# Embedding lookup, two compressed-interaction layers and a three-layer perceptron

A Trainium2 kernel in raw Bass, and a series of changes to it. Each change is traced through the code, then its result is given.

The kernel embeds 39 ids for each of 512 samples, in four tiles of 128. Small tables are read as one-hot matmuls: the vector engine writes `one_hot` blocks in `match`, the tensor engine multiplies them with three bf16 parts of the table in `look_up`, and `embed` sums the parts; larger tables come by indirect DMA. A loop of 129 steps on every queue but the pool's then runs a software pipeline: products of feature pairs, their split into a high and a low part, layer 1 with a lag of five steps, transposes, layer 2, and the perceptron. Scratch for the lookup is lodged inside buffers that are used later, such as `g`, `xa`, `z`, `w1_sb` and `wt2_sb`. All order between engines comes from counted semaphores, and rings of slots are reused after waits on the reader's count.

## The inputs

The reference program's inputs, by name, type and shape:

~~~text
dense_ctx: float32 [512, 16]
ids: int32 [512, 39]
tbl_0: float32 [125000, 16]
tbl_1: float32 [1000, 16]
tbl_2: float32 [1250, 16]
tbl_3: float32 [12500, 16]
tbl_4: float32 [1250, 16]
tbl_5: float32 [1000, 16]
tbl_6: float32 [125000, 16]
tbl_7: float32 [1250, 16]
tbl_8: float32 [1000, 16]
tbl_9: float32 [1000, 16]
tbl_10: float32 [1000, 16]
tbl_11: float32 [12500, 16]
tbl_12: float32 [125000, 16]
tbl_13: float32 [12500, 16]
tbl_14: float32 [1250, 16]
tbl_15: float32 [125000, 16]
tbl_16: float32 [12500, 16]
tbl_17: float32 [1250, 16]
tbl_18: float32 [1250, 16]
tbl_19: float32 [125000, 16]
tbl_20: float32 [1250, 16]
tbl_21: float32 [1250, 16]
tbl_22: float32 [12500, 16]
tbl_23: float32 [1000, 16]
tbl_24: float32 [12500, 16]
tbl_25: float32 [125000, 16]
tbl_26: float32 [1250, 16]
tbl_27: float32 [125000, 16]
tbl_28: float32 [12500, 16]
tbl_29: float32 [125000, 16]
tbl_30: float32 [125000, 16]
tbl_31: float32 [1250, 16]
tbl_32: float32 [1000, 16]
tbl_33: float32 [125000, 16]
tbl_34: float32 [1000, 16]
tbl_35: float32 [125000, 16]
tbl_36: float32 [12500, 16]
tbl_37: float32 [1250, 16]
tbl_38: float32 [12500, 16]
W_top1: float32 [272, 512]
b_top1: float32 [512]
W_top2: float32 [512, 256]
b_top2: float32 [256]
W_top3: float32 [256, 1]
L0_rec_W0: float32 [1521, 128]
L0_rec_W1: float32 [4992, 128]
~~~

## The kernel

This version passes the check below.

~~~python
from contextlib import ExitStack
import concourse.bass as bass
import concourse.mybir as mybir
import numpy as np
F = 39
D = 16
B = 512
O = 128
P = 128
TILES = B // P
PARTS = 3
PAIRS = F * (F + 1) // 2
BLOCKS = P // F
SHIFTS = F // 2 + 1
PT = -(-SHIFTS // BLOCKS)
ROWS = [F * min(BLOCKS, SHIFTS - BLOCKS * t) for t in range(PT)]
XP = BLOCKS * F
assert SHIFTS * F == PAIRS and F - 1 + SHIFTS - 1 < XP
CH = 512
CB = CH // D
CPT = P // CB
CHUNKS = TILES * CPT
SUBS = CH // P
SB = P // D
GW = F + 1
STEPS = CHUNKS * PT
SPT = CPT * PT
LAG = 5
B_RING = 8
B_LEAD = 5
DIRECT = [[3], [3], [], []]
WHOLE = 2
Z_LAG = 2
Z_RING = Z_LAG + 2
RING = LAG + 2
LOOK_P = 125
LOOK_MAX = 1250
LOOKS = [19, 19, 10, 10]
LOOK_SPLIT = 9
IDS_GROUP = 4
CUTS = [19, 34]
MATCH_RING = [4, 4, 5, 5]
FIRST = 1
MATCH_AT = [[], [], [0, 0, 0, 1, 1, 2, 3, 4], [5, 5, 6, 7, 8, 9, 10, 11, 12, 13]]
LOOK_AT = [[], [], [0, 1, 1, 2, 2, 3, 4, 5], [6, 7, 7, 8, 9, 10, 11, 12, 13, 14]]
REST_COLS = 1
W1_PIECES = 3
W1_FROM = 2
W0_AT = 2
COPY_XI = PT - 1 + LAG
TURN_XI = COPY_XI + 2
REST_XI = TURN_XI + 1
G_AT = [TURN_XI + 4 + 2 * r for r in range(CH // P)]
TURN_A = 1
REST_XT = TURN_A + 1
DIAG_AT = REST_XT + 1
LAST = STEPS - PT + G_AT[-1] + 1
EMBED_AT = [16, SPT + 2]
X_AT = [[], [19, 20, 21, 22], [20, 21, 22, 23], [21, 22, 23, 24]]
S2_AT = SPT - PT + G_AT[-1] + 1
S2_STEPS = [SPT - 2] * (TILES - 2) + [12]
MLP_AT = S2_AT + SPT * (TILES - 2) + 16
HID1, HID2, DC = 512, 256, 16
H1T, H2T = HID1 // P, HID2 // P
CTX_CHUNK = 6
CTX_AT = 9 * PT
CTX_ROWS = 96
XQ = 4
XD = D // XQ
def direct(s):
    return s % PT in DIRECT[s // (CPT * PT)]
SPLITS = [sum(not direct(q) for q in range(s)) for s in range(STEPS)]
DIRECT_STEPS = [s for s in range(STEPS) if direct(s)]
B_IN = [sum(16 * ROWS[q % PT] // F for q in range(s % B_RING, s + 1, B_RING)) for s in range(STEPS)]
def chunk_at(s, offset):
    i, rest = divmod(s - offset, PT)
    return i if rest == 0 and 0 <= i < CHUNKS else None
def build(nc, ids, row_numbers, small_tables, tables, order, dense_t, w0_pair, w0_mirror, w1,
          wt1, bt1, wt2, bt2, wt3, ident16, ident32, out):
    f32, bf16, f32r, i32 = mybir.dt.float32, mybir.dt.bfloat16, mybir.dt.float32r, mybir.dt.int32
    ACT, ALU = mybir.ActivationFunctionType, mybir.AluOpType
    rows_of = [tables[f].shape[0] for f in order]
    small = sum(n <= LOOK_MAX for n in rows_of)
    blocks_of = [n // LOOK_P for n in rows_of[:small]]
    classes = []
    for n in range(small):
        if classes and blocks_of[n] == blocks_of[classes[-1][0]]:
            classes[-1] = (classes[-1][0], n + 1)
        else:
            classes.append((n, n + 1))
    class_blocks = [blocks_of[lo] for lo, hi in classes]
    assert LOOKS[0] == LOOKS[1] == small and LOOKS[2] == LOOKS[3] <= classes[1][1]
    look_banks = [(0, LOOK_SPLIT), (LOOK_SPLIT, small)]
    ids_groups = [[(lo, min(lo + IDS_GROUP, n)) for lo in range(0, n, IDS_GROUP)] for n in LOOKS]
    ids_jobs = [(t, j) for j in range(2) for t in range(2)] + [(t, j) for t in range(2) for j in range(2, len(ids_groups[0]))]
    ids_jobs += [(t, j) for t in range(2, TILES) for j in range(len(ids_groups[t]))]
    ids_done = [4, 2 * len(ids_groups[0]), len(ids_jobs)]
    groups = [list(zip([0] + CUTS, CUTS + [F]))] + [[(0, F)]] * (TILES - 1)
    looks = [(0, *classes[0]), (0, *classes[1]), (2, *classes[0]), (2, classes[1][0], LOOKS[2])]
    look_class = [0, 1, 0, 1]
    look_blocks = [class_blocks[k] for k in look_class]
    first_match = [sum(look_blocks[:j]) for j in range(len(looks) + 1)]
    ctx = ExitStack()
    with ctx:
        def sb(name, shape, dt=f32):
            return ctx.enter_context(nc.sbuf_tensor(name, shape, dt))
        def bank(name):
            return ctx.enter_context(nc.psum_tensor(name, [P, 512], f32))
        def sem(name):
            return ctx.enter_context(nc.semaphore(name))
        ids_sb = sb("ids_sb", [P, TILES, F], i32)
        feat = sb("feat", [P, 2, XP * D])
        ctx_whole = feat[0:CTX_ROWS, 1, F * D:F * D + 2 * B].rearrange("p (j c) -> p j c", j=2)
        xa = sb("xa", [P, 2, P, D])
        xb = sb("xb", [P, B_RING, CH])
        id16 = sb("id16", [P, P], bf16)
        id32 = sb("id32", [P, P])
        z = sb("z", [P, Z_RING, CH])
        z_hi = sb("z_hi", [P, RING, CH], f32r)
        z_lo = sb("z_lo", [P, RING, CH], f32r)
        w0p = sb("w0p", [P, PT, O])
        w0m = sb("w0m", [P, PT, O])
        w0_hi = sb("w0_hi", [P, PT, O], f32r)
        w0_lo = sb("w0_lo", [P, PT, O], f32r)
        xi = sb("xi", [O, CH])
        xit_hi = sb("xit_hi", [P, 2, CH], f32r)
        xit_lo = sb("xit_lo", [P, 2, CH], f32r)
        xt = sb("xt", [P, 2, 2, SUBS, GW], f32r)
        diag = sb("diag", [P, 2, SB, 2, SUBS, GW], f32r)
        g = sb("g", [O, 2, GW, P])
        w1_sb = sb("w1_sb", [O, F, O])
        z1 = sb("z1", [O, B])
        z2 = sb("z2", [O, B])
        dt_sb = sb("dt_sb", [CTX_ROWS, B], f32r)
        whole = [z1, z2]
        wt1_sb = sb("wt1_sb", [P, 2, HID1])
        wt1c_sb = sb("wt1c_sb", [CTX_ROWS, HID1], f32r)
        wt2_sb = sb("wt2_sb", [P, H1T, HID2])
        wt3_sb = sb("wt3_sb", [P, H2T])
        bt1_sb = sb("bt1_sb", [P, H1T])
        bt2_sb = sb("bt2_sb", [P, H2T])
        hidden = g[:, 0, :, :].rearrange("p m b -> p (m b)")
        h1 = hidden[:, 0:H1T * B].rearrange("p (k b) -> p k b", b=B)
        h2 = hidden[:, H1T * B:(H1T + H2T) * B].rearrange("p (k b) -> p k b", b=B)
        y_sb = w0m[0:1, 0:B // O, :].rearrange("p t o -> p (t o)")
        numbers = sb("numbers", [LOOK_P, sum(class_blocks)])
        pad = sb("pad", [P, REST_COLS])
        g_mem = g[:, :, :, :].rearrange("p s m b -> p (s m b)")
        homes = {"g": g_mem, "xa": xa[:, :, :, :].rearrange("p k b d -> p (k b d)"),
                 "w1": w1_sb[:, :, :].rearrange("p m o -> p (m o)"), "z": z[:, :, :].rearrange("p k c -> p (k c)"),
                 "wt1": wt1_sb[:, :, :].rearrange("p k h -> p (k h)"), "wt2": wt2_sb[:, :, :].rearrange("p k h -> p (k h)")}
        taken = {}
        def lodge(home, size):
            at = taken.get(home, 0)
            taken[home] = at + size
            assert at + size <= homes[home].shape[1]
            return homes[home][:, at:at + size]
        table, table_top = [], []
        for (lo, hi), c in zip(classes, class_blocks):
            mem = lodge("g", PARTS * (hi - lo) * c * D)[0:LOOK_P]
            table.append(mem.rearrange("p (k c) -> p k c", k=PARTS))
            table_top.append(mem.bitcast(bf16).rearrange("p (k n c d h) -> p k n c d h", k=PARTS, n=hi - lo, d=D, h=2))
        mem = lodge("g", 2 * TILES * F)
        ids_f = mem.rearrange("p (h c) -> p h c", h=2)
        ids_top = mem.bitcast(bf16).rearrange("p (h t f w) -> p h t f w", h=2, t=TILES, w=2)
        ids16 = [lodge(home, (hi - lo) * P)[0:LOOK_P].bitcast(mybir.dt.int16).rearrange("p (t n b) -> p t n b", t=2, b=P)
                 for home, (t, lo, hi) in zip(("g", "xa", "wt1", "g"), looks)]
        one_hot_mem = [[lodge(home, (looks[k][2] - looks[k][1]) * P) for home in names]
                       for k, names in enumerate((("z", "z", "wt2", "xa"), ("w1", "w1", "w1", "xa")))]
        size = (looks[2][2] - looks[2][1]) * P
        one_hot_mem.append([homes["w1"][:, c * size:(c + 1) * size] for c in range(4)] + [homes["wt2"][:, 0:size]])
        one_hot_mem.append(one_hot_mem[2])
        one_hot = [[mem[0:LOOK_P, 0:(hi - lo) * P].bitcast(bf16).rearrange("p (t n b) -> p t n b", t=2, b=P)
                    for mem in one_hot_mem[k]] for k, (t, lo, hi) in enumerate(looks)]
        x_bank = [bank(f"x_bank{j}") for j in range(2)]
        l1_bank = [bank(f"l1_bank{j}") for j in range(2)]
        turn_bank = bank("turn_bank")
        xi_bank = bank("xi_bank")
        g_bank = bank("g_bank")
        s2_bank = bank("s2_bank")
        turn_banks = [turn_bank, xi_bank, *x_bank]
        ids_banks = [turn_bank, xi_bank, g_bank, s2_bank]
        looked_banks = [x_bank, l1_bank, [g_bank], [s2_bank]]
        ids_in = sem("ids_in")
        turner_in = sem("turner_in")
        numbers_in = sem("numbers_in")
        table_in = [sem(f"table_in{k}") for k in range(len(classes))]
        table_rest = sem("table_rest")
        ids_cast = sem("ids_cast")
        ids_rest = sem("ids_rest")
        ids_turned = sem("ids_turned")
        ids_taken = sem("ids_taken")
        matched = sem("matched")
        looked_up = sem("looked_up")
        embedded = sem("embedded")
        consts_in = sem("consts_in")
        w0_in = sem("w0_in")
        w1_in = sem("w1_in")
        mlp_in = sem("mlp_in")
        gathered = [[sem(f"gathered{bt}_{k}") for k in range(len(groups[bt]))] for bt in range(TILES)]
        widened = sem("widened")
        ctx_zeroed = sem("ctx_zeroed")
        ctx_in = sem("ctx_in")
        ctx_rounded = sem("ctx_rounded")
        ctx_split = sem("ctx_split")
        zero_src = sem("zero_src")
        rested = sem("rested")
        turn_filled = [sem(f"turn_filled{k}") for k in range(len(turn_banks))]
        turn_taken = [sem(f"turn_taken{k}") for k in range(len(turn_banks))]
        b_in = [sem(f"b_in{j}") for j in range(B_RING)]
        xt_hi_done = sem("xt_hi_done")
        w0_summed = sem("w0_summed")
        w0_rounded = sem("w0_rounded")
        w0_split = sem("w0_split")
        zeroed = sem("zeroed")
        ones_set = sem("ones_set")
        product = sem("product")
        rounded = sem("rounded")
        remainder = sem("remainder")
        l1_used = sem("l1_used")
        xi_copied = sem("xi_copied")
        xit_hi_done = sem("xit_hi_done")
        diag_in = [sem(f"diag_in{j}") for j in range(2)]
        g_summed = sem("g_summed")
        g_copied = sem("g_copied")
        s2_done = sem("s2_done")
        z_copied = sem("z_copied")
        mlp_mm = sem("mlp_mm")
        mlp_act = sem("mlp_act")
        y_copied = sem("y_copied")
        y_out = sem("y_out")
        block = ctx.enter_context(nc.Block())
        fills = [[], [], [("c", 0, 0), ("x", 0, 0), ("x", 0, 2)], [("c", 0, 1), ("x", 0, 1), ("x", 0, 3)]]
        for s in range(LAST):
            bt, v = divmod(s, SPT)
            if (i := chunk_at(s, TURN_A)) is not None:
                fills[0].append(("xt", i, 0))
            if bt + 1 < TILES:
                for q, at in enumerate(X_AT[bt + 1]):
                    if v == at:
                        fills[2 + q % 2].append(("x", bt + 1, q))
            if (i := chunk_at(s, TURN_XI)) is not None:
                fills[1].append(("xi", i, 0))
        fill = {job: (k, n) for k, jobs in enumerate(fills) for n, job in enumerate(jobs)}
        def after(sems, *job):
            k, n = fill[job]
            return sems[k], n + 1
        def features_there(engine, i):
            bt, c = divmod(i, CPT)
            if i == 0:
                for k in range(2):
                    engine.wait_ge(*after(turn_taken, "c", 0, k))
            elif c == 0 or i == 1:
                for q in (XQ - 2, XQ - 1):
                    engine.wait_ge(*after(turn_taken, "x", bt, q))
        GATE = [0, 3 * P, B]
        MLP_MM = H1T + H2T + 1
        mlp_bank = [*x_bank, l1_bank[0], s2_bank, *x_bank]
        @block.gpsimd
        def _(pool):
            pool.wait_ge(ids_in, 16)
            sent = 0
            for bt in range(TILES):
                if bt >= 2:
                    pool.wait_ge(*after(turn_filled, "x", bt - 2, XQ - 1))
                for k, (lo, hi) in enumerate(groups[bt]):
                    for n in range(max(lo, LOOKS[bt]), hi):
                        if bt:
                            nc.gpsimd.memset(pad[:], 0.0).then_inc(rested, 1)
                            pool.wait_ge(rested, sent - (F - LOOKS[0]) + 1)
                        nc.gpsimd.indirect_dma_start(
                            feat[:, bt % 2, n * D:(n + 1) * D], None, tables[order[n]],
                            bass.IndirectOffsetOnAxis(ids_sb[:, bt, order[n]:order[n] + 1], 0)
                        ).then_inc(gathered[bt][k], 16)
                        sent += 1
        @block.sync
        def _(sp):
            sp.dma_start(ids_sb[:], ids).then_inc(ids_in, 16)
            sp.dma_start(id16[:], ident16).then_inc(turner_in, 16)
            sp.dma_start(table[0][:, 0, :], small_tables[0]).then_inc(table_in[0], 16)
            sp.dma_start(numbers[:], row_numbers).then_inc(numbers_in, 16)
            for k in range(1, len(classes)):
                sp.dma_start(table[k][:, 0, :], small_tables[k]).then_inc(table_in[k], 16)
            sp.dma_start(id32[:], ident32).then_inc(consts_in, 16)
            sp.dma_start(w0p[:], w0_pair.rearrange("t p o -> p t o")).then_inc(w0_in, 16)
            sp.dma_start(w0m[:], w0_mirror.rearrange("t p o -> p t o")).then_inc(w0_in, 16)
            def spread(s):
                i, t = divmod(s, PT)
                bt, c = divmod(i, CPT)
                slot = s % B_RING
                if s >= B_RING:
                    sp.wait_ge(product, s - B_RING + 1)
                if t == 0:
                    features_there(sp, i)
                for j in range(ROWS[t] // F):
                    k = BLOCKS * t + j
                    sp.dma_start(xb[j * F:(j + 1) * F, slot, :],
                                 xa[k:k + F, bt % 2, c * CB:(c + 1) * CB, :].rearrange("p b d -> p (b d)")
                                 ).then_inc(b_in[slot], 16)
            for s in range(B_LEAD):
                spread(s)
            for s in range(LAST):
                if s + B_LEAD < STEPS:
                    spread(s + B_LEAD)
                i = chunk_at(s, DIAG_AT)
                if i is None:
                    continue
                if i == 0:
                    sp.wait_ge(zeroed, 4)
                    sp.wait_ge(ones_set, 2)
                sp.wait_ge(*after(turn_taken, "xt", i, 0))
                if i >= 2:
                    sp.wait_ge(g_summed, SUBS * (i - 1))
                for b in range(SB):
                    sp.dma_start(diag[b * D:(b + 1) * D, i % 2, b, :, :, :].rearrange("p h s m -> p (h s m)").bitcast(f32),
                                 xt[b * D:(b + 1) * D, i % 2, :, :, :].rearrange("p h s m -> p (h s m)").bitcast(f32)
                                 ).then_inc(diag_in[i % 2], 16)
                if i == CTX_CHUNK:
                    sp.wait_ge(ctx_zeroed, 1)
                    for lo in range(0, CTX_ROWS, 32):
                        sp.dma_start(ctx_whole[lo:lo + DC, 0, :], dense_t).then_inc(ctx_in, 16)
                        sp.dma_start(ctx_whole[lo:lo + DC, 1, :], wt1[2 * P:2 * P + DC, :]).then_inc(ctx_in, 16)
                if W1_FROM <= i < W1_FROM + W1_PIECES:
                    if i == W1_FROM:
                        sp.wait_ge(looked_up, first_match[-1])
                    m = slice((i - W1_FROM) * F // W1_PIECES, (i - W1_FROM + 1) * F // W1_PIECES)
                    sp.dma_start(w1_sb[:, m, :], w1.rearrange("(m n) o -> n m o", n=O)[:, m, :]).then_inc(w1_in, 16)
                if i == W1_FROM + W1_PIECES:
                    sp.dma_start(wt1_sb[:], wt1[0:2 * P, :].rearrange("(k p) h -> p k h", p=P)).then_inc(mlp_in, 16)
                    sp.dma_start(wt2_sb[:], wt2.rearrange("(k p) h -> p k h", p=P)).then_inc(mlp_in, 16)
                    sp.dma_start(wt3_sb[:], wt3).then_inc(mlp_in, 16)
                    sp.dma_start(bt1_sb[:], bt1).then_inc(mlp_in, 16)
                    sp.dma_start(bt2_sb[:], bt2).then_inc(mlp_in, 16)
            sp.wait_ge(y_copied, 2)
            sp.dma_start(out.rearrange("b o -> o b"), y_sb).then_inc(y_out, 16)
            sp.wait_ge(y_out, 16)
        @block.scalar
        def _(act):
            def take_c(k):
                act.wait_ge(*after(turn_filled, "c", 0, k))
                half = D // 2
                nc.scalar.activation(xa[0:XP, 0, 0:CB, k * half:(k + 1) * half],
                                     turn_banks[2 + k][0:XP, 0:half * CB].rearrange("p (d b) -> p b d", b=CB),
                                     ACT.Copy).then_inc(turn_taken[2 + k], 1)
            def take_x(bt, q):
                first = 0 if bt else CB
                act.wait_ge(*after(turn_filled, "x", bt, q))
                nc.scalar.activation(
                    xa[0:XP, bt % 2, first:P, q * XD:(q + 1) * XD],
                    turn_banks[2 + q % 2][0:XP, :].rearrange("p (d b) -> p b d", b=P)[:, first:P, :],
                    ACT.Copy).then_inc(turn_taken[2 + q % 2], 1)
            def take_xt(i):
                act.wait_ge(*after(turn_filled, "xt", i, 0))
                if i >= 2:
                    act.wait_ge(diag_in[i % 2], 16 * SB * (i // 2))
                nc.scalar.activation(xt[:, i % 2, 0, :, 0:F],
                                     turn_bank[:, 0:SUBS * GW].rearrange("p (s m) -> p s m", m=GW)[:, :, 0:F],
                                     ACT.Copy).then_inc(xt_hi_done, 1)
            def take_ids(job):
                t, j = ids_jobs[job]
                lo, hi = ids_groups[t][j]
                act.wait_ge(ids_turned, job + 1)
                k = next(k for k, look in enumerate(looks) if look[0] <= t < look[0] + 2 and look[1] <= lo < look[2])
                nc.scalar.activation(ids16[k][:, t - looks[k][0], lo - looks[k][1]:hi - looks[k][1], :],
                                     ids_banks[job % len(ids_banks)][0:LOOK_P, 0:(hi - lo) * P].rearrange(
                                         "p (n b) -> p n b", b=P),
                                     ACT.Copy).then_inc(ids_taken, 1)
            def widen(bt, k):
                lo, hi = groups[bt][k]
                if lo < LOOKS[bt]:
                    act.wait_ge(embedded, (2, 4, 5, 6)[bt])
                if hi > LOOKS[bt]:
                    act.wait_ge(gathered[bt][k], 16 * (hi - max(lo, LOOKS[bt])))
                if bt == TILES - 1:
                    act.wait_ge(ctx_split, 2)
                own, copies = (feat[:, bt % 2, n * F * D:(n + 1 if n == 0 else BLOCKS) * F * D] for n in range(2))
                nc.scalar.activation(copies.rearrange("p (j c) -> p j c", c=F * D)[:, :, lo * D:hi * D],
                                     own[:, lo * D:hi * D].unsqueeze(1).broadcast_to([P, BLOCKS - 1, (hi - lo) * D]),
                                     ACT.Copy).then_inc(widened, 1)
            act.wait_ge(ids_in, 16)
            nc.scalar.activation(ids_f[:, 0, :], ids_sb[:, :, :].rearrange("p t f -> p (t f)"),
                                 ACT.Copy).then_inc(ids_cast, 1)
            for job in range(len(ids_jobs)):
                take_ids(job)
            act.wait_ge(zero_src, 1)
            for i in range(2):
                for h in range(2):
                    nc.scalar.activation(diag[:, i, h * SUBS:(h + 1) * SUBS, :, :, :].rearrange("p b h s m -> p b (h s m)"),
                                         z1[:, 0:SB * GW].unsqueeze(1).broadcast_to([P, SUBS, SB * GW]),
                                         ACT.Copy).then_inc(zeroed, 1)
            act.wait_ge(w0_summed, 1)
            nc.scalar.activation(w0_hi[:], w0p[:], ACT.Copy).then_inc(w0_rounded, 1)
            for k in range(len(groups[0])):
                widen(0, k)
            take_c(0)
            def round_z(s):
                rows = ROWS[s % PT]
                if direct(s):
                    return
                at = SPLITS[s] % Z_RING
                act.wait_ge(product, s + 1)
                if s >= RING:
                    act.wait_ge(l1_used, s - RING + 1)
                nc.scalar.activation(z_hi[0:rows, s % RING, :], z[0:rows, at, :], ACT.Copy).then_inc(rounded, 1)
            def take_g(j):
                bt, block = divmod(j, CPT * SUBS)
                act.wait_ge(g_summed, j + 1)
                if bt >= 2 and block == 0:
                    act.wait_ge(s2_done, bt - 1)
                    act.wait_ge(z_copied, 2 * (bt - 1))
                nc.scalar.activation(g[:, bt % 2, :, block * SB:(block + 1) * SB],
                                     g_bank[:, 0:SB * GW].rearrange("p (b m) -> p m b", m=GW),
                                     ACT.Copy).then_inc(g_copied, 1)
            def take_xi(i):
                act.wait_ge(l1_used, PT * (i + 1))
                if i:
                    act.wait_ge(*after(turn_filled, "xi", i - 1, 0))
                nc.scalar.activation(xi[:], l1_bank[i % 2][:], ACT.Copy).then_inc(xi_copied, 1)
            def round_xit(i):
                act.wait_ge(*after(turn_filled, "xi", i, 0))
                if i >= 2:
                    act.wait_ge(g_summed, SUBS * (i - 1))
                nc.scalar.activation(xit_hi[:, i % 2, :], xi_bank[:], ACT.Copy).then_inc(xit_hi_done, 1)
            def relu(m, k):
                lo, hi = GATE[m:m + 2]
                if m == 0 and k == 0:
                    act.wait_ge(mlp_in, 16 * 5)
                    act.wait_ge(s2_done, TILES - 1)
                act.wait_ge(mlp_mm, MLP_MM * m + k + 1)
                h, bias, j = (h1, bt1_sb, k) if k < H1T else (h2, bt2_sb, k - H1T)
                nc.scalar.activation(h[:, j, lo:hi], mlp_bank[k][:, 0:hi - lo], ACT.Relu,
                                     bias=bias[:, j:j + 1]).then_inc(mlp_act, 1)
            for s in range(LAST):
                bt, v = divmod(s, SPT)
                if s == CTX_AT:
                    act.wait_ge(ctx_in, 16 * 6)
                    nc.scalar.activation(dt_sb[:], ctx_whole[:, 0, :], ACT.Copy).then_inc(ctx_rounded, 1)
                    nc.scalar.activation(wt1c_sb[:], ctx_whole[:, 1, :], ACT.Copy).then_inc(ctx_rounded, 1)
                if s < STEPS:
                    round_z(s)
                for r, at in enumerate(G_AT):
                    if (i := chunk_at(s, at)) is not None:
                        take_g(SUBS * i + r)
                if (i := chunk_at(s, COPY_XI)) is not None:
                    take_xi(i)
                if (i := chunk_at(s, TURN_XI)) is not None:
                    round_xit(i)
                if (i := chunk_at(s, TURN_A)) is not None:
                    take_xt(i)
                if s < 2:
                    take_x(0, 2 * s)
                if bt + 1 < TILES:
                    if v == X_AT[bt + 1][0] - 1:
                        widen(bt + 1, 0)
                    for q, at in enumerate(X_AT[bt + 1]):
                        if v == at:
                            take_x(bt + 1, q)
                if s >= MLP_AT and (s - MLP_AT) % 2 == 0 and (s - MLP_AT) // 2 < H1T + H2T:
                    relu(0, (s - MLP_AT) // 2)
            for k in range(H1T + H2T):
                relu(1, k)
        @block.vector
        def _(dve):
            nc.vector.memset(z1[:, 0:SB * GW], 0.0).then_inc(zero_src, 1)
            nc.vector.memset(xt[:, :, 0, :, F:GW].bitcast(f32), 1.0).then_inc(ones_set, 1)
            nc.vector.memset(xt[:, :, 1, :, F:GW].bitcast(f32), 0.0).then_inc(ones_set, 1)
            def match(k, c):
                t, lo, hi = looks[k]
                number = sum(class_blocks[:look_class[k]]) + c
                if c == 0:
                    dve.wait_ge(ids_taken, ids_done[min(k, 2)])
                    if k >= 2:
                        dve.wait_ge(looked_up, first_match[k])
                if c >= MATCH_RING[k]:
                    dve.wait_ge(looked_up, first_match[k] + c - MATCH_RING[k] + 1)
                nc.vector.tensor_scalar(one_hot[k][c % MATCH_RING[k]].rearrange("p t n b -> p (t n b)"),
                                        ids16[k].rearrange("p t n b -> p (t n b)"),
                                        numbers[:, number:number + 1], None, ALU.is_equal).then_inc(matched, 1)
            def split_table(k):
                dve.wait_ge(table_in[k], 16)
                for part in range(PARTS - 1):
                    if part:
                        dve.wait_ge(table_rest, 2 * k + 1)
                    top = table_top[k][:, part, :, :, :, 1].rearrange("p n c d -> p (n c d)")
                    nc.vector.tensor_sub(table[k][:, part + 1, :], table[k][:, part, :], top).then_inc(table_rest, 1)
            def embed(t):
                if t < 2:
                    dve.wait_ge(looked_up, first_match[2])
                    banks = look_banks
                else:
                    dve.wait_ge(looked_up, first_match[4])
                    banks = [(0, LOOKS[t])]
                    dve.wait_ge(*after(turn_filled, "x", t - 2, XQ - 1))
                for bank, (lo, hi) in enumerate(banks):
                    nc.vector.reduce_sum(
                        feat[:, t % 2, lo * D:hi * D].rearrange("p (n d) -> p n d", d=D),
                        looked_banks[t][bank][:, 0:(hi - lo) * PARTS * D].rearrange("p (n k d) -> p n d k", k=PARTS, d=D),
                        mybir.AxisListType.X).then_inc(embedded, 1)
            dve.wait_ge(ids_cast, 1)
            nc.vector.tensor_sub(ids_f[:, 1, :], ids_f[:, 0, :],
                                 ids_top[:, 0, :, :, 1].rearrange("p t f -> p (t f)")).then_inc(ids_rest, 1)
            dve.wait_ge(numbers_in, 16)
            for c in range(MATCH_RING[0]):
                match(0, c)
            split_table(0)
            for c in range(MATCH_RING[0], look_blocks[0]):
                match(0, c)
            split_table(1)
            for c in range(look_blocks[1]):
                match(1, c)
            dve.wait_ge(w0_in, 32)
            nc.vector.tensor_add(w0p[:], w0p[:], w0m[:]).then_inc(w0_summed, 1)
            embed(0)
            embed(1)
            for c in range(FIRST):
                match(2, c)
            def take_c(k):
                dve.wait_ge(*after(turn_filled, "c", 0, k))
                half = D // 2
                nc.vector.tensor_copy(xa[0:XP, 0, 0:CB, k * half:(k + 1) * half],
                                      turn_banks[2 + k][0:XP, 0:half * CB].rearrange("p (d b) -> p b d", b=CB)
                                      ).then_inc(turn_taken[2 + k], 1)
            def take_x(q):
                dve.wait_ge(*after(turn_filled, "x", 0, q))
                nc.vector.tensor_copy(xa[0:XP, 0, CB:P, q * XD:(q + 1) * XD],
                                      turn_banks[2 + q % 2][0:XP, :].rearrange("p (d b) -> p b d", b=P)[:, CB:P, :]
                                      ).then_inc(turn_taken[2 + q % 2], 1)
            take_c(1)
            def split_w0():
                dve.wait_ge(w0_rounded, 1)
                nc.vector.tensor_sub(w0_lo[:], w0p[:], w0_hi[:].bitcast(f32)).then_inc(w0_split, 1)
            def multiply(s):
                i, t = divmod(s, PT)
                bt, c = divmod(i, CPT)
                rows = ROWS[t]
                if direct(s):
                    number = s - SPLITS[s]
                    if number == 0:
                        dve.wait_ge(zeroed, 4)
                    if number >= WHOLE:
                        dve.wait_ge(l1_used, DIRECT_STEPS[number - WHOLE] + 1)
                    target = whole[number % WHOLE][0:rows, :]
                else:
                    if SPLITS[s] >= Z_RING:
                        dve.wait_ge(remainder, SPLITS[s] - Z_RING + 1)
                        dve.wait_ge(rounded, SPLITS[s] - Z_RING + 1)
                    target = z[0:rows, SPLITS[s] % Z_RING, :]
                if t == 0:
                    features_there(dve, i)
                dve.wait_ge(b_in[s % B_RING], B_IN[s])
                nc.vector.tensor_tensor(target,
                                        xa[0:rows, bt % 2, c * CB:(c + 1) * CB, :].rearrange("p b d -> p (b d)"),
                                        xb[0:rows, s % B_RING, :], ALU.mult).then_inc(product, 1)
            def rest_z(s):
                if direct(s):
                    return
                rows = ROWS[s % PT]
                dve.wait_ge(rounded, SPLITS[s] + 1)
                if s >= RING:
                    dve.wait_ge(l1_used, s - RING + 1)
                nc.vector.tensor_sub(z_lo[0:rows, s % RING, :], z[0:rows, SPLITS[s] % Z_RING, :],
                                     z_hi[0:rows, s % RING, :].bitcast(f32)).then_inc(remainder, 1)
            def rest_xit(i):
                dve.wait_ge(xit_hi_done, i + 1)
                if i >= 2:
                    dve.wait_ge(g_summed, SUBS * (i - 1))
                nc.vector.tensor_sub(xit_lo[:, i % 2, :], xi_bank[:],
                                     xit_hi[:, i % 2, :].bitcast(f32)).then_inc(turn_taken[1], 1)
            def rest_xt(i):
                dve.wait_ge(xt_hi_done, i + 1)
                if i >= 2:
                    dve.wait_ge(diag_in[i % 2], 16 * SB * (i // 2))
                nc.vector.tensor_sub(xt[:, i % 2, 1, :, 0:F],
                                     turn_bank[:, 0:SUBS * GW].rearrange("p (s m) -> p s m", m=GW)[:, :, 0:F],
                                     xt[:, i % 2, 0, :, 0:F].bitcast(f32)).then_inc(turn_taken[0], 1)
            def copy_z(bt):
                cols = slice(bt * P, (bt + 1) * P)
                dve.wait_ge(g_copied, CPT * SUBS * (bt + 1))
                nc.vector.tensor_copy(z1[:, cols], g[:, bt % 2, F, :]).then_inc(z_copied, 1)
                dve.wait_ge(s2_done, bt + 1)
                nc.vector.tensor_copy(z2[:, cols], s2_bank[:, 0:P]).then_inc(z_copied, 1)
            for s in range(LAST):
                bt, v = divmod(s, SPT)
                if s < STEPS:
                    multiply(s)
                if s < 2:
                    take_x(2 * s + 1)
                if s == CTX_CHUNK * PT:
                    nc.vector.memset(ctx_whole, 0.0).then_inc(ctx_zeroed, 1)
                if s == CTX_AT + 1:
                    dve.wait_ge(ctx_rounded, 2)
                    for j, (part, lo) in enumerate([(dt_sb, 32), (wt1c_sb, 64)]):
                        nc.vector.tensor_sub(part[lo:lo + 32, :], ctx_whole[lo:lo + 32, j, :],
                                             part[lo:lo + 32, :].bitcast(f32)).then_inc(ctx_split, 1)
                if s == W0_AT:
                    split_w0()
                if Z_LAG <= s < STEPS + Z_LAG:
                    rest_z(s - Z_LAG)
                if (i := chunk_at(s, REST_XI)) is not None:
                    rest_xit(i)
                if (i := chunk_at(s, REST_XT)) is not None:
                    rest_xt(i)
                for k in (2, 3):
                    for c, at in enumerate(MATCH_AT[k]):
                        if s == at and (k, c) >= (2, FIRST):
                            match(k, c)
                for t, at in zip((2, 3), EMBED_AT):
                    if s == at:
                        embed(t)
                tile, k = divmod(s - S2_AT, SPT)
                if 0 <= tile < TILES - 1 and k == S2_STEPS[tile]:
                    copy_z(tile)
            copy_z(TILES - 1)
            for m in range(2):
                lo, hi = GATE[m:m + 2]
                dve.wait_ge(mlp_mm, MLP_MM * (m + 1))
                nc.vector.tensor_copy(y_sb[:, lo:hi], l1_bank[1][0:1, lo:hi]).then_inc(y_copied, 1)
        @block.tensor
        def _(pe):
            def turn_ids(job):
                t, j = ids_jobs[job]
                lo, hi = ids_groups[t][j]
                if job >= len(ids_banks):
                    pe.wait_ge(ids_taken, job - len(ids_banks) + 1)
                for n in range(lo, hi):
                    for h in range(2):
                        last = nc.tensor.matmul(ids_banks[job % len(ids_banks)][0:LOOK_P, (n - lo) * P:(n - lo + 1) * P],
                                                ids_top[:, h, t, order[n]:order[n] + 1, 1].broadcast_to([P, LOOK_P]),
                                                id16[:], start=h == 0, stop=h == 1)
                last.then_inc(ids_turned, 1)
            def look_up(k, c):
                t0, lo, hi = looks[k]
                pe.wait_ge(matched, first_match[k] + c + 1)
                for t in range(t0, t0 + 2):
                    banks = look_banks if t < 2 else [(0, LOOKS[t])]
                    for n in range(lo, hi):
                        bank = next(j for j, b in enumerate(banks) if b[0] <= n < b[1])
                        at = (n - banks[bank][0]) * PARTS * D
                        last = nc.tensor.matmul(looked_banks[t][bank][:, at:at + PARTS * D],
                                                one_hot[k][c % MATCH_RING[k]][:, t - t0, n - lo, :],
                                                table_top[look_class[k]][:, :, n - classes[look_class[k]][0], c, :, 1],
                                                start=(t, bank) not in opened,
                                                stop=c == look_blocks[k] - 1 and n == banks[bank][1] - 1)
                        opened.add((t, bank))
                last.then_inc(looked_up, 1)
            def turn_free(*job):
                k, n = fill[job]
                if n:
                    pe.wait_ge(turn_taken[k], n)
            def turned(bt, d):
                return feat[:, bt % 2, :].rearrange("p (m d) -> p m d", d=D)[:, :, d]
            def turn_c(k):
                if k == 0:
                    pe.wait_ge(widened, len(groups[0]))
                half = D // 2
                for d in range(half):
                    last = nc.tensor.transpose(turn_banks[2 + k][0:XP, d * CB:(d + 1) * CB],
                                               turned(0, k * half + d)[0:CB], id32[0:CB, 0:CB])
                last.then_inc(turn_filled[2 + k], 1)
            def turn_x(bt, q):
                turn_free("x", bt, q)
                if bt and q == 0:
                    pe.wait_ge(widened, len(groups[0]) + bt)
                for d in range(XD):
                    last = nc.tensor.transpose(turn_banks[2 + q % 2][0:XP, d * P:(d + 1) * P], turned(bt, q * XD + d), id32[:])
                last.then_inc(turn_filled[2 + q % 2], 1)
            def turn_a(i):
                bt, c = divmod(i, CPT)
                features_there(pe, i)
                turn_free("xt", i, 0)
                for r in range(SUBS):
                    b0 = c * CB + r * SB
                    last = nc.tensor.transpose(turn_bank[:, r * GW:(r + 1) * GW],
                                               xa[0:GW, bt % 2, b0:b0 + SB, :].rearrange("p b d -> p (b d)"),
                                               id32[0:GW, 0:GW])
                last.then_inc(turn_filled[fill["xt", i, 0][0]], 1)
            def layer1(s):
                i, t = divmod(s, PT)
                bank, slot, rows = l1_bank[i % 2], s % RING, ROWS[t]
                if s == 0:
                    pe.wait_ge(w0_split, 1)
                    pe.wait_ge(embedded, 4)
                if direct(s):
                    pe.wait_ge(product, s + 1)
                else:
                    pe.wait_ge(remainder, SPLITS[s] + 1)
                if t == 0 and i >= 2:
                    pe.wait_ge(xi_copied, i - 1)
                if direct(s):
                    nc.tensor.matmul(bank[:], w0p[0:rows, t, :], whole[(s - SPLITS[s]) % WHOLE][0:rows, :],
                                     start=t == 0, stop=t == PT - 1).then_inc(l1_used, 1)
                else:
                    nc.tensor.matmul(bank[:], w0_hi[0:rows, t, :], z_hi[0:rows, slot, :], start=t == 0, stop=False)
                    nc.tensor.matmul(bank[:], w0_hi[0:rows, t, :], z_lo[0:rows, slot, :], start=False, stop=False)
                    nc.tensor.matmul(bank[:], w0_lo[0:rows, t, :], z_hi[0:rows, slot, :],
                                     start=False, stop=t == PT - 1).then_inc(l1_used, 1)
            def turn_xi(i):
                pe.wait_ge(xi_copied, i + 1)
                turn_free("xi", i, 0)
                for r in range(SUBS):
                    last = nc.tensor.transpose(xi_bank[:, r * P:(r + 1) * P], xi[:, r * P:(r + 1) * P], id32[:])
                last.then_inc(turn_filled[fill["xi", i, 0][0]], 1)
            def g_block(j):
                i, r = divmod(j, SUBS)
                if r == 0:
                    pe.wait_ge(*after(turn_taken, "xi", i, 0))
                    pe.wait_ge(diag_in[i % 2], 16 * SB * (i // 2 + 1))
                if j:
                    pe.wait_ge(g_copied, j)
                else:
                    pe.wait_ge(embedded, 5)
                x_hi, x_lo = (diag[:, i % 2, :, h, r, :] for h in range(2))
                y_hi, y_lo = (w[:, i % 2, r * P:(r + 1) * P] for w in (xit_hi, xit_lo))
                o = g_bank[:, 0:SB * GW].rearrange("p (b m) -> p b m", m=GW)
                nc.tensor.matmul(o, y_hi, x_hi, start=True, stop=False)
                nc.tensor.matmul(o, y_hi, x_lo, start=False, stop=False)
                nc.tensor.matmul(o, y_lo, x_hi, start=False, stop=True).then_inc(g_summed, 1)
            def layer2(bt, first, end):
                if first == end:
                    return
                if first == 0:
                    if bt == 0:
                        pe.wait_ge(w1_in, 16 * W1_PIECES)
                        pe.wait_ge(embedded, 6)
                    pe.wait_ge(g_copied, CPT * SUBS * (bt + 1))
                    if bt:
                        pe.wait_ge(z_copied, 2 * bt)
                for m in range(first, end):
                    last = nc.tensor.matmul(s2_bank[:, 0:P], w1_sb[:, order[m], :], g[:, bt % 2, m, :],
                                            start=m == 0, stop=m == F - 1)
                if end == F:
                    last.then_inc(s2_done, 1)
            def mlp1(m, k, first=True, second=True):
                lo, hi = GATE[m:m + 2]
                o = mlp_bank[k][:, 0:hi - lo]
                h = slice(k * P, (k + 1) * P)
                if first:
                    if m:
                        pe.wait_ge(mlp_act, (H1T + H2T))
                    if m == 0 and k == 0:
                        pe.wait_ge(ctx_split, 2)
                    nc.tensor.matmul(o, wt1c_sb[:, h], dt_sb[:, lo:hi], start=True, stop=False)
                    nc.tensor.matmul(o, wt1_sb[:, 0, h], z1[:, lo:hi], start=False, stop=False)
                if second:
                    nc.tensor.matmul(o, wt1_sb[:, 1, h], z2[:, lo:hi], start=False, stop=True).then_inc(mlp_mm, 1)
            def mlp2(m, k):
                lo, hi = GATE[m:m + 2]
                for kk in range(H1T):
                    if k == 0:
                        pe.wait_ge(mlp_act, (H1T + H2T) * m + kk + 1)
                    last = nc.tensor.matmul(mlp_bank[H1T + k][:, 0:hi - lo], wt2_sb[:, kk, k * P:(k + 1) * P],
                                            h1[:, kk, lo:hi], start=kk == 0, stop=kk == H1T - 1)
                last.then_inc(mlp_mm, 1)
            def mlp3(m):
                lo, hi = GATE[m:m + 2]
                if m:
                    pe.wait_ge(y_copied, 1)
                for k in range(H2T):
                    pe.wait_ge(mlp_act, (H1T + H2T) * m + H1T + k + 1)
                    last = nc.tensor.matmul(l1_bank[1][0:1, lo:hi], wt3_sb[:, k:k + 1], h2[:, k, lo:hi],
                                            start=k == 0, stop=k == H2T - 1)
                last.then_inc(mlp_mm, 1)
            opened = set()
            pe.wait_ge(turner_in, 16)
            pe.wait_ge(ids_rest, 1)
            for job in range(ids_done[1]):
                turn_ids(job)
            pe.wait_ge(table_rest, 2)
            for c in range(look_blocks[0]):
                look_up(0, c)
            for job in range(ids_done[1], len(ids_jobs)):
                turn_ids(job)
            pe.wait_ge(table_rest, 4)
            for c in range(look_blocks[1]):
                look_up(1, c)
            pe.wait_ge(ids_taken, len(ids_jobs))
            pe.wait_ge(consts_in, 16)
            for k in range(2):
                turn_c(k)
            for s in range(LAST):
                bt, v = divmod(s, SPT)
                if s < 2:
                    turn_x(0, 2 * s)
                    turn_x(0, 2 * s + 1)
                for k in (2, 3):
                    for c, at in enumerate(LOOK_AT[k]):
                        if s == at:
                            look_up(k, c)
                if (i := chunk_at(s, TURN_A)) is not None:
                    turn_a(i)
                if bt + 1 < TILES:
                    for q, at in enumerate(X_AT[bt + 1]):
                        if v == at:
                            turn_x(bt + 1, q)
                if (i := chunk_at(s, TURN_XI)) is not None:
                    turn_xi(i)
                for r, at in enumerate(G_AT):
                    if (i := chunk_at(s, at)) is not None:
                        g_block(SUBS * i + r)
                tile, k = divmod(s - S2_AT, SPT)
                if 0 <= tile < TILES - 1 and k < S2_STEPS[tile]:
                    layer2(tile, F * k // S2_STEPS[tile], F * (k + 1) // S2_STEPS[tile])
                if LAG <= s < STEPS + LAG:
                    layer1(s - LAG)
                if s >= MLP_AT and (s - MLP_AT) % 2 == 0 and (s - MLP_AT) // 2 < H1T + H2T:
                    k = (s - MLP_AT) // 2
                    if k == 0:
                        pe.wait_ge(mlp_in, 16 * 5)
                        pe.wait_ge(z_copied, 2 * (TILES - 1))
                    if k < H1T:
                        mlp1(0, k)
                    else:
                        mlp2(0, k - H1T)
            mlp3(0)
            layer2(TILES - 1, 0, F)
            pe.wait_ge(z_copied, 2 * TILES - 1)
            for k in range(3):
                mlp1(1, k, second=False)
            pe.wait_ge(z_copied, 2 * TILES)
            for k in range(3):
                mlp1(1, k, first=False)
            for k in range(3, H1T):
                mlp1(1, k)
            for k in range(H2T):
                mlp2(1, k)
            mlp3(1)
def _pairs():
    pairs = np.full((PT, P, 2), -1)
    for k in range(SHIFTS):
        t, j = divmod(k, BLOCKS)
        for n in range(F):
            pairs[t, j * F + n] = n, (n + k) % F
    return pairs
def kernel(**inputs):
    import concourse.bacc as bacc
    import ml_dtypes
    from concourse.bass_utils import run_bass_kernel_spmd
    a = {k: np.asarray(v) for k, v in inputs.items()}
    rows = [a[f"tbl_{f}"].shape[0] for f in range(F)]
    order = sorted(range(F), key=lambda f: rows[f])
    pairs = _pairs()
    w0 = a["L0_rec_W0"]
    w0_pair = np.zeros((PT, P, O), w0.dtype)
    w0_mirror = np.zeros((PT, P, O), w0.dtype)
    for t, p in zip(*np.nonzero(pairs[:, :, 1] >= 0)):
        n, m = (order[x] for x in pairs[t, p])
        w0_pair[t, p] = w0[n * F + m]
        if n != m:
            w0_mirror[t, p] = w0[m * F + n]
    small = [n for n in sorted(rows) if n <= LOOK_MAX]
    assert all(n % LOOK_P == 0 for n in small)
    blocks = sorted({n // LOOK_P for n in small})
    arrays = {
        "ids": np.ascontiguousarray(a["ids"].reshape(TILES, P, F).transpose(1, 0, 2)),
        "dense_t": np.ascontiguousarray(a["dense_ctx"].T),
        "w0_pair": w0_pair,
        "w0_mirror": w0_mirror,
        "w1": a["L0_rec_W1"],
        "wt1": a["W_top1"],
        "bt1": np.ascontiguousarray(a["b_top1"].reshape(H1T, P).T),
        "wt2": a["W_top2"],
        "bt2": np.ascontiguousarray(a["b_top2"].reshape(H2T, P).T),
        "wt3": np.ascontiguousarray(a["W_top3"].reshape(H2T, P).T),
        "row_numbers": np.concatenate([np.arange(LOOK_P * c, dtype=np.float32).reshape(LOOK_P, c) for c in blocks], axis=1),
        "ident16": np.eye(P, dtype=ml_dtypes.bfloat16),
        "ident32": np.eye(P, dtype=np.float32),
    }
    for k, c in enumerate(blocks):
        arrays[f"small_{k}"] = np.concatenate([a[f"tbl_{f}"].reshape(LOOK_P, c * D) for f in order
                                               if rows[f] == LOOK_P * c], axis=1)
    arrays.update({f"tbl_{f}": a[f"tbl_{f}"] for f in range(F)})
    nc = bacc.Bacc("TRN2", target_bir_lowering=False, num_devices=1)
    aps = {k: nc.dram_tensor(k, v.shape, mybir.dt.from_np(v.dtype), kind="ExternalInput").ap()
           for k, v in arrays.items()}
    tables = [aps.pop(f"tbl_{f}") for f in range(F)]
    small_tables = [aps.pop(f"small_{k}") for k in range(len(blocks))]
    out = nc.dram_tensor("y", (B, 1), mybir.dt.float32, kind="ExternalOutput").ap()
    build(nc, tables=tables, small_tables=small_tables, order=order, out=out, **aps)
    return run_bass_kernel_spmd(nc, [arrays], core_ids=[0]).results[0]["y"]
~~~

## The check

Each version is built for the chip and then run in the instruction-level simulator with its race detector on. The run must end, and the outputs must be finite and agree with the reference within bounds. A version can fail by a data race (a PSUM bank conflict among them), a semaphore race, a deadlock, NaN or inf, wrong values, a read of memory that it has not written, or a refusal by the build. The simulator fills memory that was never written with NaN and refuses most reads of bytes that still belong to an earlier tile.

## Change 1, to the kernel above

~~~diff
--- before.py
+++ after.py
@@ -40,9 +40,8 @@
 IDS_GROUP = 4
 CUTS = [19, 34]
 MATCH_RING = [4, 4, 5, 5]
-FIRST = 1
-MATCH_AT = [[], [], [0, 0, 0, 1, 1, 2, 3, 4], [5, 5, 6, 7, 8, 9, 10, 11, 12, 13]]
-LOOK_AT = [[], [], [0, 1, 1, 2, 2, 3, 4, 5], [6, 7, 7, 8, 9, 10, 11, 12, 13, 14]]
+MATCH_AT = [[], [], [0] * 5 + [0, 1, 2], [3, 3, 4, 5, 6, 7, 8, 9, 10, 11]]
+LOOK_AT = [[], [], [0, 0, 1, 1, 2, 3, 4, 5], [5, 6, 6, 7, 8, 9, 10, 11, 12, 13]]
 REST_COLS = 1
 W1_PIECES = 3
 W1_FROM = 2
@@ -55,7 +54,7 @@
 REST_XT = TURN_A + 1
 DIAG_AT = REST_XT + 1
 LAST = STEPS - PT + G_AT[-1] + 1
-EMBED_AT = [16, SPT + 2]
+EMBED_AT = [15, SPT + 2]
 X_AT = [[], [19, 20, 21, 22], [20, 21, 22, 23], [21, 22, 23, 24]]
 S2_AT = SPT - PT + G_AT[-1] + 1
 S2_STEPS = [SPT - 2] * (TILES - 2) + [12]
@@ -332,7 +331,7 @@
                     sp.dma_start(bt1_sb[:], bt1).then_inc(mlp_in, 16)
                     sp.dma_start(bt2_sb[:], bt2).then_inc(mlp_in, 16)
             sp.wait_ge(y_copied, 2)
-            sp.dma_start(out.rearrange("b o -> o b"), y_sb).then_inc(y_out, 16)
+            sp.dma_start(out.rearrange("b o -> o b"), y_sb[:]).then_inc(y_out, 16)
             sp.wait_ge(y_out, 16)
         @block.scalar
         def _(act):
@@ -512,7 +511,7 @@
             nc.vector.tensor_add(w0p[:], w0p[:], w0m[:]).then_inc(w0_summed, 1)
             embed(0)
             embed(1)
-            for c in range(FIRST):
+            for c in range(MATCH_RING[2]):
                 match(2, c)
             def take_c(k):
                 dve.wait_ge(*after(turn_filled, "c", 0, k))
@@ -602,7 +601,7 @@
                     rest_xt(i)
                 for k in (2, 3):
                     for c, at in enumerate(MATCH_AT[k]):
-                        if s == at and (k, c) >= (2, FIRST):
+                        if s == at and (k, c) >= (2, MATCH_RING[2]):
                             match(k, c)
                 for t, at in zip((2, 3), EMBED_AT):
                     if s == at:
~~~

The change issues the first `MATCH_RING[2]` matches of look 2 before `take_c(1)`, moves later `match` and `look_up` calls and `embed(2)` to earlier steps, and writes `y_sb[:]` in the output DMA. Two things are to be checked: whether each `match(k, c)` runs once and after the last read of its `one_hot` slot, and whether the `looked_up` waits in `match` and `embed` close no cycle with the tensor queue.

The early loop issues blocks 0 to 4 of look 2. The filter `(k, c) >= (2, MATCH_RING[2])` drops those five entries of `MATCH_AT[2]` and leaves blocks 5, 6 and 7 at steps 0, 1 and 2; look 3's ten entries all pass. `match(2, 0)` waits for `looked_up` 18, every read of looks 0 and 1, and blocks 1 to 4 stand behind it on the vector queue, a strict FIFO by the Trainium skill's "PSUM — Partial Sum Buffer". Blocks 5 to 7 wait for 19, 20 and 21, the readers of slots 0 to 2. Each block runs once, after its slot's last read.

Counts 19 and 20 come from tensor step 0 and 21 from step 1, whose newest needs from the vector queue, `take_c(1)` and `take_x(1)`, are issued earlier. `match(3, 0)` at vector step 3 waits for 26 from tensor step 5, fed by `match(2, 7)` at vector step 2. `embed(2)` at step 15 waits for 36 from tensor step 13; `layer1(7)` before it needs `rest_z(7)` at vector step 9, and `look_up(3, 9)` needs vector step 11. No circle closes. `y_sb[:]` covers the same `[1, 512]` view.

Verdict: it passes the check.

Result: the version passed the check.

## Change 2, on top of change 1

This one passes the check and is taken as given; a later change starts from it.

~~~diff
--- before.py
+++ after.py
@@ -331,7 +331,7 @@
                     sp.dma_start(bt1_sb[:], bt1).then_inc(mlp_in, 16)
                     sp.dma_start(bt2_sb[:], bt2).then_inc(mlp_in, 16)
             sp.wait_ge(y_copied, 2)
-            sp.dma_start(out.rearrange("b o -> o b"), y_sb[:]).then_inc(y_out, 16)
+            sp.dma_start(out.rearrange("b o -> o b"), y_sb).then_inc(y_out, 16)
             sp.wait_ge(y_out, 16)
         @block.scalar
         def _(act):
~~~

## Change 3, on top of change 2

~~~diff
--- before.py
+++ after.py
@@ -40,8 +40,9 @@
 IDS_GROUP = 4
 CUTS = [19, 34]
 MATCH_RING = [4, 4, 5, 5]
-MATCH_AT = [[], [], [0] * 5 + [0, 1, 2], [3, 3, 4, 5, 6, 7, 8, 9, 10, 11]]
-LOOK_AT = [[], [], [0, 0, 1, 1, 2, 3, 4, 5], [5, 6, 6, 7, 8, 9, 10, 11, 12, 13]]
+FIRST = 1
+MATCH_AT = [[], [], [0, 0, 0, 1, 1, 2, 3, 4], [5, 5, 6, 7, 8, 9, 10, 11, 12, 13]]
+LOOK_AT = [[], [], [0, 1, 1, 2, 2, 3, 4, 5], [6, 7, 7, 8, 9, 10, 11, 12, 13, 14]]
 REST_COLS = 1
 W1_PIECES = 3
 W1_FROM = 2
~~~

The change defines `FIRST` again and restores the later `MATCH_AT` and `LOOK_AT` steps, while the early loop and its filter keep `MATCH_RING[2]` and `EMBED_AT` keeps 15. Two things are to be checked: whether the early loop and `MATCH_AT` together issue every `match(2, c)` exactly once, and whether `embed(2)` at step 15 can wait for the last `look_up(3, c)` at step 14 without a cycle.

The early loop runs `range(MATCH_RING[2])`, blocks 0 to 4, and the filter `(k, c) >= (2, MATCH_RING[2])` skips the first five entries of `[0, 0, 0, 1, 1, 2, 3, 4]`. Blocks 5, 6 and 7 follow at steps 2, 3 and 4, then look 3's ten at steps 5 to 13. `matched` climbs from 18 to 36 in the order that `look_up` counts, so every block is issued once. Blocks 5 to 7 wait for `looked_up` 19, 20 and 21, from tensor steps 0, 1 and 1.

`embed(2)` waits for `looked_up` 36, from `look_up(3, 9)` early in tensor step 14. That needs `match(3, 9)` at vector step 13, which waits for 31 from tensor step 9. Before it, `layer1(8)` at tensor step 13 needs `remainder` 8 from `rest_z(8)` at vector step 10. `turn_xi(0)` in the same tensor step needs `xi_copied` 1 from scalar step 11, which stands behind `product` 12 from vector step 11 and `l1_used` 7 from tensor step 11. `match(3, 0)` at vector step 5 waits for 26 from tensor step 5, fed by `match(2, 7)` at vector step 4. The tensor queue first needs `embed(2)` for `embedded` 5 in `g_block(0)`, step 17. All of step 15's needs lie before it, and no circle closes.

Verdict: it passes the check.

Result: the version passed the check.

## Change 4, to the kernel above

~~~diff
--- before.py
+++ after.py
@@ -512,7 +512,7 @@
             nc.vector.tensor_add(w0p[:], w0p[:], w0m[:]).then_inc(w0_summed, 1)
             embed(0)
             embed(1)
-            for c in range(FIRST):
+            for c in range(MATCH_RING[2]):
                 match(2, c)
             def take_c(k):
                 dve.wait_ge(*after(turn_filled, "c", 0, k))
~~~

The change makes the loop before `take_c(1)` issue `MATCH_RING[2]` matches of look 2 instead of `FIRST`, leaving the step loop's filter as it was. Two things are to be checked: whether the two loops together issue each `match(2, c)` exactly once, so that `matched` counts as `look_up` expects, and whether no `one_hot[2]` slot is written while a `look_up` may still read it.

The early loop now issues `match(2, 0)` to `match(2, 4)`. The filter `(k, c) >= (2, FIRST)` with `FIRST = 1` drops only block 0, so `[0, 0, 0, 1, 1, 2, 3, 4]` issues blocks 1 and 2 again at step 0 and 3 and 4 again at step 1. Look 2 raises `matched` 12 times for 8 blocks, while `look_up(2, c)` waits for `18 + c + 1`.

`look_up(2, 1)` at tensor step 1 waits for `matched` 20, which the early `match(2, 1)` supplies. The second `match(2, 1)` writes the same slot in `w1_sb`; with c = 1 below the ring of 5 it waits for no `looked_up`. The tensor queue's newest tie to the vector queue is `turn_taken[3]` 2 in `turn_x(0, 3)`, from `take_x(1)`, which stands just ahead of that second write. Write and read are unordered: a data race.

The rewritten bytes are equal, but the count can harm a chip: `look_up(2, 5)` waits for 24, which the second `match(2, 1)` reaches before `match(2, 5)`. That read stands at tensor step 3, so the slot race is met first.

Verdict: it fails with a data race.

Result: the version failed with a data race.

~~~text
RaceCondition: Single-core race (core 0)
READ(w1_sb) without proper synchronization with prior op WRITE(w1_sb) which is DVE instruction #40, but this READ is only synchronized with DVE instructions through #39.
Prior Instruction I-1892 : DVE TensorScalarPtr out=[dt.bfloat16@w1_sb_set+2048:[[9984, 125], [1, 2048]]] in=[dt.int16@wt1_sb_set:[[2048, 125], [1, 2048]], dt.float32@numbers_set+1:[[18, 125], [1, 1]]] op0=AluOpType.is_equal reverse0=False op1=AluOpType.bypass reverse1=False apply_transpose=False is_tensor_scalar_addr=False is_scalar_tensor_tensor=False is_tensor_tensor_scan=False negate_second_output=False  update:S[matched]++1
[cut]
~~~

## Change 5, on top of change 1

~~~diff
--- before.py
+++ after.py
@@ -141,7 +141,7 @@
         hidden = g[:, 0, :, :].rearrange("p m b -> p (m b)")
         h1 = hidden[:, 0:H1T * B].rearrange("p (k b) -> p k b", b=B)
         h2 = hidden[:, H1T * B:(H1T + H2T) * B].rearrange("p (k b) -> p k b", b=B)
-        y_sb = w0m[0:1, 0:B // O, :].rearrange("p t o -> p (t o)")
+        y_sb = sb("y_sb", [1, B])
         numbers = sb("numbers", [LOOK_P, sum(class_blocks)])
         pad = sb("pad", [P, REST_COLS])
         g_mem = g[:, :, :, :].rearrange("p s m b -> p (s m b)")
~~~

The change gives `y_sb` an SBUF tensor of its own, `[1, B]`, in place of a view of `w0m`. Two things are to be checked: whether the 2 KiB per partition that it reserves fits in SBUF beside all the other tensors, and whether the `y_copied` copies and the output DMA through `y_sb[:]` address the new tensor with the shapes they had before.

`sb("y_sb", [1, B])` asks for 512 fp32 values, 2,048 bytes, and a one-partition tensor reserves its bytes on all 128 partitions. The view cost nothing, and `w0m` stays allocated. The Trainium skill's "SBUF — State Buffer" gives 224 − 16, about 208 KiB usable, at most 212,992 bytes per partition.

Before that line stand `g` 40,960, `diag` 20,480, `w1_sb` 19,968, `xa` and `xb` 32,768, `feat` 14,976, `z_hi` and `z_lo` 28,672, the four `w0` tensors 14,336, `z` 8,192 and the `xit` pair 8,192: 188,544 bytes. The smaller tensors from `ids_sb` to `bt2_sb` add 22,416, for 210,960. No more than 2,032 bytes are left, fewer than 2,048, so the allocation of `y_sb` does not fit.

As for shapes, the copies write `y_sb[:, lo:hi]` as `[1, 384]` and `[1, 128]` by `GATE`, and `y_sb[:]` is `[1, 512]`, like `out.rearrange("b o -> o b")`. They agree, but the allocation stands ahead of every engine block, and the build stops there.

Verdict: the build refuses it.

Result: the version was refused by the build.

~~~text
AssertionError: ran out of SBUF while allocating tensor y_sb (dt.float32[1, 512]); need 2048B, have 1816B (base=227528, top=229344)
  line 877, in kernel: build(nc, tables=tables, small_tables=small_tables, order=order, out=out, **aps)
  line 144, in build: y_sb = sb("y_sb", [1, B])
  line 105, in sb: return ctx.enter_context(nc.sbuf_tensor(name, shape, dt))
~~~

## Change 6, to the kernel above

~~~diff
--- before.py
+++ after.py
@@ -142,7 +142,7 @@
         hidden = g[:, 0, :, :].rearrange("p m b -> p (m b)")
         h1 = hidden[:, 0:H1T * B].rearrange("p (k b) -> p k b", b=B)
         h2 = hidden[:, H1T * B:(H1T + H2T) * B].rearrange("p (k b) -> p k b", b=B)
-        y_sb = w0m[0:1, 0:B // O, :].rearrange("p t o -> p (t o)")
+        y_sb = sb("y_sb", [1, B])
         numbers = sb("numbers", [LOOK_P, sum(class_blocks)])
         pad = sb("pad", [P, REST_COLS])
         g_mem = g[:, :, :, :].rearrange("p s m b -> p (s m b)")
~~~

The change allocates `y_sb` as a separate `[1, B]` SBUF tensor instead of a view of `w0m`, and the output DMA still names it as `y_sb`. Two things are to be checked: whether `dma_start` accepts the tensor that `sb` returns without an index, and whether its 2 KiB per partition fits in SBUF beside the tensors already allocated.

`sb` returns what `nc.sbuf_tensor` yields, where `y_sb` used to be an access pattern cut from `w0m`. The DMA that names it bare, `sp.dma_start(out.rearrange("b o -> o b"), y_sb)`, stands inside the `@block.sync` function. `nc.Block()` is entered only after all `sb` calls, so the allocation is met before that argument matters.

The tensor needs 512 × 4 = 2,048 bytes, reserved on all 128 partitions although it has one row. By the Trainium skill's "SBUF — State Buffer", a partition's 224 KiB less 16 KiB of descriptor scratch leaves about 208 KiB, at most 212,992 bytes. Allocated earlier are `xa`, `xb` and `feat` with 47,744; `z`, `z_hi` and `z_lo` with 36,864; `g`, `diag` and `w1_sb` with 81,408; the four `w0` tensors with 14,336; `xi`, the `xit` pair and `xt` with 12,800; `z1`, `z2`, `dt_sb`, `wt1_sb`, `wt1c_sb` and `wt2_sb` with 16,384; ids, identities, biases and `wt3_sb` with 1,424. They sum to 210,960, which leaves no more than 2,032. `y_sb` is larger than the space left, and the build ends at its allocation.

Verdict: the build refuses it.

Result: the version was refused by the build.

~~~text
AssertionError: ran out of SBUF while allocating tensor y_sb (dt.float32[1, 512]); need 2048B, have 1816B (base=227528, top=229344)
  line 878, in kernel: build(nc, tables=tables, small_tables=small_tables, order=order, out=out, **aps)
  line 145, in build: y_sb = sb("y_sb", [1, B])
  line 106, in sb: return ctx.enter_context(nc.sbuf_tensor(name, shape, dt))
~~~
